# A change to a kernel

A Trainium2 kernel in Tile for eight cores. Each change is traced through the code before it is run; then its result is given, and at the end why.

## The inputs

From the reference program:

~~~python
kernel_name = 'mk_decoder_preln_d1_seqx_r4_75b89a'
~~~

The reference program's inputs, by name, type and shape, before any split over the cores:

~~~text
x: bfloat16 [4, 512, 512]
ctx_1024: bfloat16 [4, 512, 256]
L0_attn_Wq: bfloat16 [512, 2048]
L0_attn_Wk: bfloat16 [512, 128]
L0_attn_Wv: bfloat16 [512, 128]
L0_attn_Wo: bfloat16 [2048, 512]
L0_xattn_in_proj_w: bfloat16 [512, 256]
L0_xattn_conv_w: bfloat16 [512, 1, 4]
L0_xattn_conv_b: bfloat16 [512]
L0_xattn_x_proj_w: bfloat16 [48, 512]
L0_xattn_dt_proj_w: bfloat16 [512, 16]
L0_xattn_dt_proj_b: bfloat16 [512]
L0_xattn_A_log: bfloat16 [512, 16]
L0_xattn_D: bfloat16 [512]
L0_ffn_gate_w: bfloat16 [32, 512]
L0_ffn_gate_bias: bfloat16 [32]
L0_ffn_fc1_w: bfloat16 [256, 512]
L0_ffn_fc2_w: bfloat16 [512, 256]
L0_ffn_w1: bfloat16 [32, 256, 256]
L0_ffn_w2: bfloat16 [32, 256, 256]
L0_ffn_shared_up_w: bfloat16 [1024, 512]
L0_ffn_shared_down_w: bfloat16 [512, 1024]
~~~

## The kernel

This version passes the check below.

~~~python
from contextlib import ExitStack
import numpy as np
import ml_dtypes
import concourse.bass as bass
from concourse import mybir
from concourse.libnrt import get_dma_mask_from_physical, logical_to_physical_core_id
F32 = mybir.dt.float32
BF = mybir.dt.bfloat16
F16 = mybir.dt.float16
AF = mybir.ActivationFunctionType
ALU = mybir.AluOpType
PSUM = bass.MemoryType.PSUM
POOL = mybir.EngineType.Pool
PAIR = ("core_a", "core_b")
ALL = ("core_a", "core_b", "hbm")
SCALE = float(1.0 / np.sqrt(128.0))
def input_shard_spec():
    return {
        "x": (PAIR, None, None),
        "ctx_1024": (PAIR, None, None),
        "L0_ffn_w1": (ALL, None, None),
        "L0_ffn_w2": (ALL, None, None),
        "L0_ffn_shared_up_w": (ALL, None),
        "L0_ffn_shared_down_w": (None, ALL),
    }
def _route(arm, peer):
    src = arm.logical
    dst = src - src % 8 + peer
    ps = logical_to_physical_core_id(src)
    pd = logical_to_physical_core_id(dst)
    return pd % 8, arm.pa.rid, get_dma_mask_from_physical(ps, pd)
def _consts():
    eye = np.eye(128, dtype=np.float32)
    mk = np.zeros((2, 128, 2, 128), np.float32)
    mk[0, :, 0] = eye
    mk[1, :, 1] = eye
    ic = np.zeros((128, 160), np.float32)
    ic[:, 0:128] = eye
    for n in range(32):
        ic[16 + n, 128 + n] = 1
        ic[80 + n, 128 + n] = 1
    return mk, ic
def _sz(dt):
    return 4 if dt == F32 else 2
def kernel(tc, ins, outs):
    nc = tc.nc
    out = outs[0]
    x = ins["x"]
    ctx = ins["ctx_1024"]
    W = {k.split("_", 2)[2] if k.startswith("L0_") else k: v for k, v in ins.items()}
    bf = ml_dtypes.bfloat16
    mk_np, ic_np = _consts()
    hS = nc.sync.partition_id() % 2
    own = bass.ds(hS, 1)
    hV = nc.vector.partition_id() % 2
    ownV = bass.ds(hV, 1)
    with ExitStack() as st:
        P = st.enter_context(tc.tile_pool(name="P", bufs=1))
        PS = st.enter_context(tc.tile_pool(name="PS", bufs=1, space=PSUM))
        DR = st.enter_context(tc.tile_pool(name="DR", bufs=1, space=bass.MemoryType.DRAM))
        nm = [0]
        def T(shape, dt, name, off, bufs=1):
            return P.tile(shape, dt, name=name, tag=name, bufs=bufs, offset=off)
        class Region:
            def __init__(self, base, size):
                self.p, self.end = base, base + size
            def __call__(self, shape, dt, name, bufs=1):
                n = _sz(dt) * int(np.prod(shape[1:]))
                n = (n + 31) // 32 * 32
                off = self.p
                self.p += n * bufs
                assert self.p <= self.end, (name, self.p, self.end)
                if bufs > 1:
                    return lambda: T(shape, dt, name, off, bufs)
                return T(shape, dt, name, off)
        def ps(tag, bufs, shape=(128, 512), dt=F32):
            nm[0] += 1
            return PS.tile(list(shape), dt, name=f"{tag}{nm[0]}", tag=tag, bufs=bufs)
        K = 1024
        base = [0]
        def region(size):
            size = int(size)
            r = base[0]
            base[0] += size
            return r, size
        cst = region(106.75 * K)
        rW, rA, rE, rM, rD, rX = (region(k * K) for k in (16, 16, 27, 10, 24, 8))
        C = Region(*cst)
        every = C([128, 8, 5120], BF, "every")
        gpar = C([128, 2, 2, 128], F32, "gpar")
        xdr = C([112, 512], F32, "xdr")
        gath = nc.dram_tensor("gath", [2, 8, 128, 512], BF).ap()
        cc = st.enter_context(
            tc.collective(
                replica_groups=[list(range(8))],
                shared_outs=[every[:], gpar[:], xdr[:], gath],
                sems=6,
            )
        )
        s_w, s_x, s_g, s_o = cc.sems[0], cc.sems[1], cc.sems[2:4], cc.sems[4:6]
        def cnt(src, dst):
            return bin(get_dma_mask_from_physical(
                logical_to_physical_core_id(src), logical_to_physical_core_id(dst)
            )).count("1")
        def pair_send(dst, srcs, sem):
            for arm in tc.SwitchCoreId([POOL], n=128):
                r = arm.logical % 8
                tp, rid, mask = _route(arm, r ^ 1)
                cc.remote_dma(
                    dst, srcs[r % 2], remote_sem=sem, pid=tp, routing_id=rid, dma_engine_mask=mask
                )
                cc.wait_inc(sem, cnt(arm.logical ^ 1, arm.logical), acquire=[dst], expected_ns=4000)
        A = Region(rD[0] + 4 * K, 28 * K)
        D = Region(*rD)
        xnT = D([128, 4, 512], F16, "xnT")
        E = Region(*rE)
        blk = "(j two p) {0} -> two p j {1}"
        inw = A([128, 2, 256], BF, "inw")
        ctx_sb = A([128, 4, 256], BF, "ctx_sb")
        idc = C([128, 160], BF, "idc")
        xs = C([128, 2, 2, 512], BF, "xs")
        cw = C([128, 2, 4], BF, "cw")
        cb = C([128, 2], BF, "cb")
        xpw = A([48, 2, 128], BF, "xpw")
        dtw = C([128, 2, 112], BF, "dtw")
        dtb = C([128, 2], BF, "dtb")
        dpar = C([128, 2], BF, "dpar")
        alog = C([128, 2, 16], BF, "alog")
        wk = A([128, 4, 128], BF, "wk")
        wv = A([128, 4, 128], BF, "wv")
        nc.vector.memset(dtw[:], 0.0)
        nc.sync.dma_start(out=inw[:], in_=W["in_proj_w"].rearrange("(j two p) d -> two p j d", two=2, p=128)[own])
        nc.scalar.dma_start(out=ctx_sb[:], in_=ctx[0].rearrange("(b p) m -> p b m", p=128))
        nc.scalar.dma_start(out=idc[:], in_=nc.inline_tensor(ic_np.astype(bf), name="c_id")[:, :])
        nc.sync.dma_start(out=cw[:], in_=W["conv_w"].rearrange("(j two p) o t -> two p j (o t)", two=2, p=128)[own])
        nc.sync.dma_start(out=cb[:], in_=W["conv_b"].rearrange("(j two p) -> two p j", two=2, p=128)[own])
        nc.sync.dma_start(out=xpw[:], in_=W["x_proj_w"].rearrange("r (j two p) -> two r j p", two=2, p=128)[own])
        xv = x[0].rearrange("(j two p) d -> p j two d", two=2, p=128)
        for j in range(2):
            nc.scalar.dma_start(out=xs[:, j], in_=xv[:, j])
        dv = W["dt_proj_w"].rearrange("(j two p) r -> two p j r", two=2, p=128)
        nc.sync.dma_start(out=dtw[:, :, 0:16], in_=dv[own])
        nc.sync.dma_start(out=dtb[:], in_=W["dt_proj_b"].rearrange("(j two p) -> two p j", two=2, p=128)[own])
        nc.sync.dma_start(out=alog[:], in_=W["A_log"].rearrange("(j two p) n -> two p j n", two=2, p=128)[own])
        nc.sync.dma_start(out=dpar[:], in_=W["D"].rearrange("(j two p) -> two p j", two=2, p=128)[own])
        nc.sync.dma_start(out=wk[:], in_=W["Wk"].rearrange("(k p) e -> p k e", p=128))
        nc.sync.dma_start(out=wv[:], in_=W["Wv"].rearrange("(k p) e -> p k e", p=128))
        w1n = E([128, 4, 2, 256], BF, "w1n")
        w2n = E([128, 4, 2, 256], BF, "w2n")
        upn = E([128, 4, 128], BF, "upn")
        dnn = E([128, 4, 128], BF, "dnn")
        fc1n = E([128, 2, 512], BF, "fc1n")
        fc2n = E([128, 4, 256], BF, "fc2n")
        gwn = E([32, 512], BF, "gwn")
        xn = E([128, 4, 512], F16, "xn")
        gb = C([128, 32], BF, "gb")
        mk = C([128, 2, 128], F32, "mk")
        nc.sync.dma_start(out=w1n[:], in_=W["w1"].rearrange("e (a p) l -> p e a l", p=128))
        nc.sync.dma_start(out=w2n[:], in_=W["w2"].rearrange("e (a p) l -> p e a l", p=128))
        nc.sync.dma_start(out=upn[:], in_=W["shared_up_w"].rearrange("p (k d) -> p k d", k=4))
        nc.sync.dma_start(out=dnn[:], in_=W["shared_down_w"].rearrange("(k p) i -> p k i", p=128))
        WQ = W["Wq"].rearrange("(k p) e -> p k e", p=128)
        def wload(name, slot, src):
            t = T([128, 4, 512], BF, name, slot)
            nc.sync.dma_start(out=t[:], in_=src)
            return t
        WO = W["Wo"].rearrange("(k p) e -> p k e", p=128)
        wqs = [wload("wq0", rW[0], WQ[:, :, 0:512])]
        nc.sync.dma_start(out=fc1n[:], in_=W["fc1_w"].rearrange("(a p) d -> p a d", p=128))
        nc.sync.dma_start(out=fc2n[:], in_=W["fc2_w"].rearrange("(a p) d -> p a d", p=128))
        nc.sync.dma_start(out=gwn[:], in_=W["gate_w"][:, :])
        nc.sync.dma_start(out=gb[:], in_=W["gate_bias"][:].unsqueeze(0).to_broadcast([128, 32]))
        nc.sync.dma_start(out=mk[:], in_=nc.inline_tensor(mk_np, name="c_mk")[own])
        for k in range(1, 4):
            wqs.append(wload(f"wq{k}", rW[0] + 4 * K * k, WQ[:, :, 512 * k : 512 * (k + 1)]))
        wos = [None, None] + [
            wload(f"wo{k}", rA[0] + (2 + (k - 2)) * 4 * K, WO[:, 4 * k : 4 * k + 4, :]) for k in (2, 3)
        ]
        idb = idc[:, 0:128]
        idh = C([128, 128], F16, "idh")
        nc.vector.tensor_copy(idh[:], idb)
        idf = C([128, 128], F32, "idf")
        nc.gpsimd.tensor_copy(idf[:], idb)
        cbf = C([128, 2], F32, "cbf")
        nc.vector.tensor_copy(cbf[:], cb[:])
        cwf = C([128, 2, 4], F32, "cwf")
        nc.vector.tensor_copy(cwf[:], cw[:])
        mhalf = C([128, 1], F32, "mhalf")
        nc.vector.memset(mhalf[:], -0.5)
        ctxT = A([128, 2, 512], BF, "ctxT")
        inT = A([128, 2, 256], BF, "inT")
        t = ps("m", 2, (128, 2, 512), BF)
        for m in range(2):
            for b in range(4):
                nc.tensor.transpose(
                    t[:, m, b * 128 : (b + 1) * 128], ctx_sb[:, b, m * 128 : (m + 1) * 128], idb
                )
        nc.scalar.copy(ctxT[:], t[:])
        t = ps("m", 2, (128, 2, 256), BF)
        for m in range(2):
            for b in range(2):
                nc.tensor.transpose(
                    t[:, m, b * 128 : (b + 1) * 128], inw[:, b, m * 128 : (m + 1) * 128], idb
                )
        nc.vector.tensor_copy(inT[:], t[:])
        diag = A([128, 8, 128], BF, "diag")
        for e in range(2):
            for k in range(4):
                nc.vector.tensor_scalar(
                    diag[:, e * 4 + k, :], idb, cwf[:, e, k : k + 1], None, ALU.mult
                )
        xpT = A([128, 2, 112], BF, "xpT")
        nc.gpsimd.memset(xpT[:], 0.0)
        t = ps("m", 2, (128, 2, 64), BF)
        for e in range(2):
            nc.tensor.transpose(t[:, e, 0:48], xpw[:, e, :], idb[0:48, 0:48])
        nc.vector.tensor_copy(xpT[:, :, 0:48], t[:, :, 0:48])
        nc.vector.tensor_copy(xpT[:, :, 64:112], t[:, :, 0:48])
        dtT = C([112, 2, 128], BF, "dtT")
        nc.vector.tensor_copy(dtw[:, :, 64:80], dtw[:, :, 0:16])
        t = ps("m", 2, (128, 2, 128), BF)
        for j in range(2):
            nc.tensor.transpose(t[0:112, j, :], dtw[:, j, :], idb)
        nc.vector.tensor_copy(dtT[:], t[0:112, :, :])
        u = C([128, 2, 512], F32, "u")
        xh = A([128, 2, 515], BF, "xh")
        xl = A([128, 2, 515], BF, "xl")
        nc.gpsimd.memset(xh[:, :, 0:3], 0.0)
        nc.gpsimd.memset(xl[:, :, 0:3], 0.0)
        uh = A([128, 2, 512], BF, "uh")
        ul = A([128, 2, 512], BF, "ul")
        for e in range(2):
            p = ps("m", 2)
            for k in range(2):
                nc.tensor.matmul(
                    p[:], lhsT=inT[:, k, e * 128 : (e + 1) * 128], rhs=ctxT[:, k, :],
                    start=(k == 0), stop=(k == 1),
                )
            nc.scalar.copy(xh[:, e, 3:515], p[:])
            nc.vector.tensor_tensor(xl[:, e, 3:515], p[:], xh[:, e, 3:515], ALU.subtract)
            q = ps("S", 2)
            i = 0
            for k in range(4):
                for s in (xh, xl):
                    nc.tensor.matmul(
                        q[:], lhsT=diag[:, e * 4 + k, :], rhs=s[:, e, k : k + 512],
                        start=(i == 0), stop=(i == 7),
                    )
                    i += 1
            nc.scalar.activation(u[:, e, :], q[:], AF.Silu, bias=cbf[:, e : e + 1])
            nc.vector.tensor_copy(uh[:, e, :], u[:, e, :])
            nc.vector.tensor_tensor(ul[:, e, :], u[:, e, :], uh[:, e, :], ALU.subtract)
        p = ps("m", 2)
        for e in range(2):
            for k, s in enumerate((uh, ul)):
                nc.tensor.matmul(
                    p[0:112, :], lhsT=xpT[:, e, :], rhs=s[:, e, :],
                    start=(e == 0 and k == 0), stop=(e == 1 and k == 1),
                )
        xdp = A([112, 512], F32, "xdp")
        nc.scalar.copy(xdp[:], p[0:112, :])
        pair_send(xdr[:], (xdp[:], xdp[:]), s_x)
        f_s6 = C([128, 6], F32, "s6", 4)
        f_mv = C([128, 2], F32, "mv", 4)
        f_rs = C([128, 1], F32, "rs", 4)
        def ln_stats(src):
            s6, mv, rs = f_s6(), f_mv(), f_rs()
            nc.vector.bn_stats(s6[:], src)
            nc.vector.bn_aggr(mv[:], s6[:])
            nc.vector.tensor_scalar(mv[:, 1:2], mv[:, 1:2], 1e-5, None, ALU.add)
            nc.gpsimd.tensor_tensor(rs[:], mv[:, 1:2], mhalf[:], ALU.pow)
            return mv, rs
        for b in range(4):
            mv, rs = ln_stats(xs[:, b // 2, b % 2, :])
            nc.vector.tensor_scalar(
                xn[:, b, :], xs[:, b // 2, b % 2, :], mv[:, 0:1], rs[:], ALU.subtract, ALU.mult
            )
            t = ps("m", 2, (128, 4, 128), F16)
            for k in range(4):
                nc.tensor.transpose(t[:, k, :], xn[:, b, k * 128 : (k + 1) * 128], idh[:])
            nc.scalar.copy(xnT[:, :, b * 128 : (b + 1) * 128], t[:])
        xqT = C([128, 4, 2, 128], F16, "xqT")
        for j in range(2):
            nc.vector.tensor_copy(
                xqT[:, :, j : j + 1, :],
                xnT[:].rearrange("p k (j two q) -> p k j two q", j=2, two=2)[:, :, j, ownV, :],
            )
        kT = C([128, 512], F16, "kT")
        p = ps("m", 2)
        for k in range(4):
            nc.tensor.matmul(p[:], lhsT=wk[:, k, :], rhs=xnT[:, k, :], start=(k == 0), stop=(k == 3))
        nc.scalar.copy(kT[:], p[:])
        va = C([128, 4, 129], F16, "va")
        nc.gpsimd.memset(va[:, :, 128:129], 1.0)
        p = ps("m", 2)
        for b in range(4):
            for k in range(4):
                nc.tensor.matmul(
                    p[:, b * 128 : (b + 1) * 128], lhsT=xnT[:, k, b * 128 : (b + 1) * 128],
                    rhs=wv[:, k, :], start=(k == 0), stop=(k == 3),
                )
        nc.vector.tensor_copy(va[:, :, 0:128], p[:].rearrange("p (b e) -> p b e", b=4))
        mine = T([128, 5120], BF, "mine", rM[0])
        for e in range(4):
            t = ps("m", 2, (128, 1024), BF)
            for kl in range(2):
                for a in range(2):
                    nc.tensor.transpose(
                        t[:, kl * 256 + a * 128 : kl * 256 + (a + 1) * 128],
                        w1n[:, e, a, kl * 128 : (kl + 1) * 128], idb,
                    )
                    nc.tensor.transpose(
                        t[:, 512 + kl * 256 + a * 128 : 512 + kl * 256 + (a + 1) * 128],
                        w2n[:, e, a, kl * 128 : (kl + 1) * 128], idb,
                    )
            (nc.vector.tensor_copy if e % 2 else nc.scalar.copy)(mine[:, e * 1024 : (e + 1) * 1024], t[:])
        t = ps("m", 2, (128, 1024), BF)
        for k in range(4):
            nc.tensor.transpose(t[:, k * 128 : (k + 1) * 128], upn[:, k, :], idb)
            nc.tensor.transpose(t[:, 512 + k * 128 : 512 + (k + 1) * 128], dnn[:, k, :], idb)
        nc.scalar.copy(mine[:, 4096:5120], t[:])
        inc_w = cc.remote_dma_broadcast_einops(
            every[:], mine[:], remote_sem=s_w, repeat="R p f -> S p R f"
        )
        fc1T = C([128, 4, 256], BF, "fc1T")
        fc2T = C([128, 2, 512], BF, "fc2T")
        gwT = C([128, 4, 32], BF, "gwT")
        t = ps("m", 2, (128, 4, 256), BF)
        for k in range(4):
            for a in range(2):
                nc.tensor.transpose(
                    t[:, k, a * 128 : (a + 1) * 128], fc1n[:, a, k * 128 : (k + 1) * 128], idb
                )
        nc.scalar.copy(fc1T[:], t[:])
        t = ps("m", 2, (128, 2, 512), BF)
        for k in range(2):
            for a in range(4):
                nc.tensor.transpose(
                    t[:, k, a * 128 : (a + 1) * 128], fc2n[:, a, k * 128 : (k + 1) * 128], idb
                )
        nc.vector.tensor_copy(fc2T[:], t[:])
        t = ps("m", 2, (128, 4, 32), BF)
        for k in range(4):
            nc.tensor.transpose(t[:, k, :], gwn[:, k * 128 : (k + 1) * 128], idb[0:32, 0:32])
        nc.scalar.copy(gwT[:], t[:])
        xd32 = A([112, 512], F32, "xd32")
        nc.vector.tensor_tensor(xd32[:], xdp[:], xdr[:], ALU.add)
        xd = C([112, 512], BF, "xd")
        nc.vector.tensor_copy(xd[:], xd32[:])
        nc.vector.tensor_tensor(xd[64:112, :], xd32[64:112, :], xd[64:112, :], ALU.subtract)
        dtbf = C([128, 2], F32, "dtbf")
        nc.vector.tensor_copy(dtbf[:], dtb[:])
        dpf = C([128, 2], F32, "dpf")
        nc.vector.tensor_copy(dpf[:], dpar[:])
        dt = T([128, 2, 512], F32, "dt", rX[0])
        dtu = T([128, 2, 512], F32, "dtu", rX[0] + 4 * K)
        for j in range(2):
            p = ps("m", 2)
            nc.tensor.matmul(p[:], lhsT=dtT[:, j, :], rhs=xd[:], start=True, stop=True)
            nc.scalar.activation(dt[:, j, :], p[:], AF.Softplus, bias=dtbf[:, j : j + 1])
            nc.vector.tensor_tensor(dtu[:, j, :], dt[:, j, :], u[:, j, :], ALU.mult)
        aexp = C([128, 2, 16], F32, "aexp")
        nc.scalar.activation(aexp[:], alog[:], AF.Exp)
        aneg = C([128, 2, 16], F32, "aneg")
        nc.vector.tensor_scalar(aneg[:], aexp[:], -1.0, None, ALU.mult)
        for k in range(2):
            wos[k] = wload(f"wo{k}", rW[0] + 4 * K * k, WO[:, 4 * k : 4 * k + 4, :])
        f_pT = D([128, 4, 512], F16, "pT", 2)
        f_qT = D([128, 2, 256], F16, "qT", 2)
        f_o16 = D([128, 2, 2, 128], F16, "o16", 2)
        f_rc = C([128, 2, 1], F32, "rc", 4)
        oTt = D([128, 16, 256], F16, "oT")
        H = [dict() for _ in range(8)]
        def at_q(hp):
            d = H[hp]
            d["q"] = f_qT()
            wq = wqs[hp // 2]
            p = ps("m", 2)
            for a in range(2):
                for k in range(4):
                    c = (hp % 2) * 256 + a * 128
                    nc.tensor.matmul(
                        p[:, a * 256 : (a + 1) * 256], lhsT=wq[:, k, c : c + 128],
                        rhs=xqT[:, k, :, :], start=(k == 0), stop=(k == 3),
                    )
            nc.scalar.copy(d["q"][:], p[:].rearrange("p (a q) -> p a q", a=2))
        def at_s(hp, t4):
            d = H[hp]
            if t4 == 0:
                d["p"] = f_pT()
            s = ps("S", 2)
            nc.tensor.matmul(
                s[:], lhsT=kT[:, t4 * 128 : (t4 + 1) * 128], rhs=d["q"][:], start=True, stop=True
            )
            nc.scalar.activation(d["p"][:, t4, :], s[:], AF.Exp, scale=SCALE)
        def at_av(hp):
            d = H[hp]
            d["av"] = []
            for qb in range(2):
                av = ps("m", 2, (128, 2, 129))
                for a in range(2):
                    for t4 in range(4):
                        c = a * 256 + qb * 128
                        nc.tensor.matmul(
                            av[:, a, :], lhsT=d["p"][:, t4, c : c + 128], rhs=va[:, t4, :],
                            start=(t4 == 0), stop=(t4 == 3),
                        )
                d["av"].append(av)
        def at_norm(hp):
            d = H[hp]
            d["o"] = f_o16()
            for qb in range(2):
                rc = f_rc()
                av = d["av"][qb]
                nc.vector.reciprocal(rc[:], av[:, :, 128:129])
                nc.vector.tensor_tensor(
                    d["o"][:, qb, :, :], av[:, :, 0:128], rc[:].to_broadcast([128, 2, 128]), ALU.mult
                )
        def at_t(hp):
            d = H[hp]
            t = ps("m", 2, (128, 4, 128), F16)
            for a in range(2):
                for qb in range(2):
                    nc.tensor.transpose(t[:, a * 2 + qb, :], d["o"][:, qb, a, :], idh[:])
            nc.scalar.copy(
                oTt[:, 2 * hp : 2 * hp + 2, :].rearrange("p a q -> p (a q)"),
                t[:].rearrange("p a q -> p (a q)"),
            )
        E2 = Region(*rE)
        f_da = E2([128, 2, 256], F32, "da", 4)
        f_ss = E2([128, 2, 256], F32, "ss", 7)
        f_bs = E2([128, 1, 256], F32, "bs", 3)
        f_yt = lambda: T([128, 2, 256], F32, "yt", rE[0] + 8 * K + 14 * K + 3 * K)
        carry = C([128, 16, 2], F32, "carry")
        U = [dict() for _ in range(32)]
        y = [None, None]
        def lsl(i):
            c = i // 16
            return slice(c * 256, (c + 1) * 256)
        def sc_bc(i):
            u_ = [(0, i), (1, i - 2)]
            u_ = [(k, m) for k, m in u_ if 0 <= m < 32]
            bc = ps("bc", 2, (128, 2, 256))
            for k, m in u_:
                col = 128 + 16 * k + m % 16
                nc.tensor.matmul(
                    bc[:, k, :], lhsT=idc[0:112, col : col + 1].to_broadcast([112, 128]),
                    rhs=xd[:, lsl(m)], start=True, stop=True,
                )
            if i < 32:
                bs = f_bs()
                nc.scalar.copy(bs[:, 0, :], bc[:, 0, :])
                U[i]["bs"] = bs
            if i >= 2:
                U[i - 2]["c"] = bc
        def sc_da(i):
            da = f_da()
            U[i]["da"] = da
            for j in range(2):
                nc.scalar.activation(
                    da[:, j, :], dt[:, j, lsl(i)], AF.Exp, scale=aneg[:, j, i % 16 : i % 16 + 1]
                )
        def sc_db(i):
            ss = f_ss()
            U[i]["s"] = ss
            nc.gpsimd.tensor_tensor(
                ss[:], dtu[:, :, lsl(i)], U[i]["bs"][:].to_broadcast([128, 2, 256]), ALU.mult
            )
        def sc_scan(i):
            ss, da = U[i]["s"], U[i]["da"]
            for j in range(2):
                nc.vector.tensor_tensor_scan(
                    ss[:, j, :], da[:, j, :], ss[:, j, :],
                    0.0 if i < 16 else carry[:, i % 16, j : j + 1], ALU.mult, ALU.add,
                )
        def sc_carry(i):
            if i < 16:
                nc.gpsimd.tensor_copy(carry[:, i, :], U[i]["s"][:, :, 255])
        def sc_mul(i):
            ss = U[i]["s"]
            nc.vector.tensor_tensor(
                ss[:], ss[:], U[i]["c"][:, 1:2, :].to_broadcast([128, 2, 256]), ALU.mult
            )
        def sc_add(i):
            if i % 2:
                nc.gpsimd.tensor_tensor(U[i]["s"][:], U[i - 1]["s"][:], U[i]["s"][:], ALU.add)
        def sc_sum(i):
            if i % 2:
                n = i % 16
                if n == 1:
                    y[i // 16] = ps("y", 1, (128, 2, 256))
                nc.tensor.matmul(
                    y[i // 16][:], lhsT=idf[:], rhs=U[i]["s"][:], start=(n == 1), stop=(n == 15)
                )
        def step(i, extras):
            if i + 2 < 34:
                sc_bc(i + 2)
            if i + 2 < 32:
                sc_da(i + 2)
            if 0 <= i - 1 < 32:
                sc_carry(i - 1)
            if i + 1 < 32:
                sc_db(i + 1)
            if i < 32:
                sc_scan(i)
            if 0 <= i - 2 < 32:
                sc_add(i - 2)
            if 0 <= i - 1 < 32:
                sc_mul(i - 1)
            for f in extras:
                f()
            if 0 <= i - 3 < 32:
                sc_sum(i - 3)
        H0 = 2
        for hp in range(H0):
            at_q(hp)
            for t4 in range(4):
                at_s(hp, t4)
            at_av(hp)
            at_norm(hp)
            at_t(hp)
        A2 = Region(*rA)
        x1 = A2([128, 2, 512], F32, "x1")
        z = A2([128, 2, 512], F32, "z")
        x2 = A2([128, 2, 512], F32, "x2")
        f_nb = C([128, 1], F32, "nb", 2)
        OP = [None, None]
        def oproj(qb, lo, hi):
            if lo == 0:
                OP[qb] = ps("m", 2)
            for k in range(lo, hi):
                nc.tensor.matmul(
                    OP[qb][:], lhsT=oTt[:, k, qb * 128 : (qb + 1) * 128], rhs=wos[k // 4][:, k % 4, :],
                    start=(k == 0), stop=(k == 15),
                )
        LS = [None, None]
        def x1_a(qb):
            nc.vector.tensor_tensor(
                x1[:, qb : qb + 1, :], OP[qb][:].unsqueeze(1), xs[:, qb, ownV, :], ALU.add
            )
            LS[qb] = ln_stats(x1[:, qb, :])
        def x1_b(qb):
            mv, rs = LS[qb]
            nb = f_nb()
            nc.vector.tensor_scalar(nb[:], mv[:, 0:1], rs[:], -1.0, ALU.mult, ALU.mult)
            nc.scalar.activation(z[:, qb, :], x1[:, qb, :], AF.Silu, bias=nb[:], scale=rs[:])
        f_g = A2([128, 2, 2, 128], F32, "g", 2)
        def finish_scan(c):
            L = slice(c * 256, (c + 1) * 256)
            g = f_g()
            yt = f_yt()
            for j in range(2):
                nc.vector.scalar_tensor_tensor(
                    yt[:, j, :], u[:, j, L], dpf[:, j : j + 1], y[c][:, j, :], ALU.mult, ALU.add
                )
                nc.vector.tensor_tensor(
                    g[:, :, j, :], yt[:, j, :].rearrange("p (r l) -> p r l", r=2),
                    z[:, j, L].rearrange("p (r l) -> p r l", r=2), ALU.mult,
                )
            pair_send(gpar[:, c], (g[:, 1], g[:, 0]), s_g[c])
            return g
        D2 = Region(*rD)
        f_nf = D2([128, 512], F32, "nf", 1)
        f_nh = D2([128, 512], BF, "nh", 1)
        f_nl = D2([128, 512], BF, "nl", 1)
        f_nxT = D2([128, 4, 128], BF, "nxT", 2)
        f_nlT = D2([128, 4, 128], BF, "nlT", 2)
        f_hs = D2([128, 8, 128], BF, "hs", 2)
        f_rl = D2([128, 2, 2, 128], BF, "rl", 3)
        f_rw = D2([128, 2, 2, 128], BF, "rw", 2)
        f_hT = D2([128, 2, 2, 128], BF, "hT", 2)
        f_xl = D2([128, 2, 128], BF, "xlT", 2)
        f_yl = D2([128, 2, 128], BF, "ylT", 2)
        f_ob = D2([128, 512], BF, "ob", 2)
        f_cwT = D2([32, 128], BF, "cwT", 2)
        GS = {k: C([128, n], F32, "g_" + k) for k, n in
              (("ex", 32), ("sc", 32), ("sb", 32), ("m8", 32), ("gs", 8), ("g8", 8), ("pen", 4),
               ("t8", 8), ("ws", 32), ("sum", 1))}
        f_cwb = C([128, 32], BF, "cwb", 2)
        N = [dict(), dict()]
        def h_x2(j, g):
            p = ps("m", 2)
            for c in range(4):
                jj, hh = c // 2, c % 2
                pc = p[:, c * 128 : (c + 1) * 128]
                nc.tensor.matmul(pc, lhsT=g[:, hh, jj, :], rhs=mk[:, hh, :], start=True, stop=False)
                nc.tensor.matmul(pc, lhsT=gpar[:, j, jj, :], rhs=mk[:, 1 - hh, :], start=False, stop=True)
            nc.vector.tensor_tensor(x2[:, j, :], x1[:, j, :], p[:], ALU.add)
            N[j]["ln"] = ln_stats(x2[:, j, :])
        def h_nf(j):
            mv, rs = N[j]["ln"]
            nf, nh = f_nf, f_nh
            nc.vector.tensor_scalar(nf[:], x2[:, j, :], mv[:, 0:1], rs[:], ALU.subtract, ALU.mult)
            nc.scalar.copy(nh[:], nf[:])
        def h_nl(j):
            nc.vector.tensor_tensor(f_nl[:], f_nf[:], f_nh[:], ALU.subtract)
        def h_t(j, which):
            s = (f_nh, f_nl)[which]
            d = (f_nxT, f_nlT)[which]()
            N[j]["nx" if which == 0 else "nl"] = d
            t = ps("m", 2, (128, 4, 128), BF)
            for k in range(4):
                nc.tensor.transpose(t[:, k, :], s[:, k * 128 : (k + 1) * 128], idb)
            nc.scalar.copy(d[:], t[:])
        def h_gate(j):
            lg = ps("m", 2, (128, 32))
            i = 0
            for s in (N[j]["nx"], N[j]["nl"]):
                for k in range(4):
                    nc.tensor.matmul(
                        lg[:], lhsT=s[:, k, :], rhs=gwT[:, k, :], start=(i == 0), stop=(i == 7)
                    )
                    i += 1
            ex = N[j]["ex"] = GS["ex"]
            nc.scalar.activation(ex[:], lg[:], AF.Exp, scale=-1.0)
        def h_route(j):
            ex = N[j]["ex"]
            sc, sb, m8, gs, g8, pen, t8, wsl_, sm = (GS[k] for k in
                ("sc", "sb", "m8", "gs", "g8", "pen", "t8", "ws", "sum"))
            nc.vector.tensor_scalar(ex[:], ex[:], 1.0, None, ALU.add)
            nc.vector.reciprocal(sc[:], ex[:])
            nc.vector.tensor_tensor(sb[:], sc[:], gb[:], ALU.add)
            for q in range(4):
                nc.vector.max(out=m8[:, 8 * q : 8 * q + 8], in_=sb[:, 8 * q : 8 * q + 8])
            nc.vector.memset(gs[:, 4:8], -1e30)
            m83 = m8[:].rearrange("p (a b) -> p a b", a=4)
            nc.vector.tensor_tensor(gs[:, 0:4], m83[:, :, 0], m83[:, :, 1], ALU.add)
            nc.vector.max(out=g8[:], in_=gs[:])
            nc.vector.tensor_scalar(pen[:], gs[:, 0:4], g8[:, 1:2], -1e30, ALU.is_lt, ALU.mult)
            sb3 = sb[:].rearrange("p (a b) -> p a b", a=4)
            nc.vector.tensor_tensor(
                sb3, sb3, pen[:].unsqueeze(2).to_broadcast([128, 4, 8]), ALU.add
            )
            nc.vector.max(out=t8[:], in_=sb[:])
            nc.vector.scalar_tensor_tensor(wsl_[:], sb[:], t8[:, 7:8], sc[:], ALU.is_ge, ALU.mult)
            nc.vector.tensor_reduce(sm[:], wsl_[:], mybir.AxisListType.X, ALU.add)
            nc.vector.reciprocal(sm[:], sm[:])
            cwb = N[j]["cwb"] = f_cwb()
            nc.vector.tensor_scalar(cwb[:], wsl_[:], sm[:], 2.5, ALU.mult, ALU.mult)
        def h_cw(j):
            cwb = N[j]["cwb"]
            t = ps("m", 2, (128, 128), BF)
            nc.tensor.transpose(t[0:32, :], cwb[:], idb)
            cwT = f_cwT()
            nc.vector.tensor_copy(cwT[:], t[0:32, :])
            cwd = DR.tile([32, 128], BF, name=f"cwd{j}", tag=f"cwd{j}")
            nc.sync.dma_start(out=cwd[:], in_=cwT[:])
            cwbc = T([128, 32, 1, 128], BF, f"cwbc{j}", rE[0] if j else rM[0])
            nc.sync.dma_start(
                out=cwbc[:].rearrange("p a b c -> p (a b c)"),
                in_=cwd[:].rearrange("e t -> (e t)").unsqueeze(0).to_broadcast([128, 4096]),
            )
            N[j]["cw"] = cwbc
        def l_lat(j):
            xlT = N[j]["xl"] = f_xl()
            nxT = N[j]["nx"]
            p = ps("m", 2, (128, 2, 128))
            for a in range(2):
                for k in range(4):
                    nc.tensor.matmul(
                        p[:, a, :], lhsT=fc1T[:, k, a * 128 : (a + 1) * 128], rhs=nxT[:, k, :],
                        start=(k == 0), stop=(k == 3),
                    )
            nc.scalar.copy(xlT[:], p[:])
        def l_up(j, i):
            nxT = N[j]["nx"]
            if i == 0:
                N[j]["hs"] = f_hs()
            p = ps("S", 2, (128, 4, 128))
            for a in range(4):
                for k in range(4):
                    nc.tensor.matmul(
                        p[:, a, :], lhsT=every[:, i + a, 4096 + k * 128 : 4096 + (k + 1) * 128],
                        rhs=nxT[:, k, :], start=(k == 0), stop=(k == 3),
                    )
            rl = f_rl()
            r3 = rl[:].rearrange("p a b t -> p (a b) t")
            nc.scalar.activation(r3, p[:], AF.Relu)
            nc.vector.tensor_tensor(N[j]["hs"][:, i : i + 4, :], r3, r3, ALU.mult)
        def l_down(j):
            acc = N[j]["acc"] = ps("m", 2)
            for i in range(8):
                nc.tensor.matmul(
                    acc[:], lhsT=N[j]["hs"][:, i, :], rhs=every[:, i, 4608:5120], start=(i == 0), stop=False
                )
        def e_up(j, ep):
            p = ps("S", 2, (128, 2, 2, 128))
            w = every[:, ep // 2]
            xlT = N[j]["xl"]
            for e2 in range(2):
                o = ((2 * ep + e2) % 4) * 1024
                for a in range(2):
                    for k in range(2):
                        nc.tensor.matmul(
                            p[:, e2, a, :], lhsT=w[:, o + k * 256 + a * 128 : o + k * 256 + (a + 1) * 128],
                            rhs=xlT[:, k, :], start=(k == 0), stop=(k == 1),
                        )
            rl, rw, hT = f_rl(), f_rw(), f_hT()
            nc.scalar.activation(rl[:], p[:], AF.Relu)
            nc.vector.tensor_tensor(
                rw[:], rl[:], N[j]["cw"][:, 2 * ep : 2 * ep + 2].to_broadcast([128, 2, 2, 128]), ALU.mult
            )
            nc.vector.tensor_tensor(hT[:], rw[:], rl[:], ALU.mult)
            N[j][ep] = hT
        def e_down(j, ep):
            w = every[:, ep // 2]
            hT = N[j][ep]
            if ep == 0:
                N[j]["yl"] = ps("yl", 1, (128, 2, 128))
            yl = N[j]["yl"]
            for e2 in range(2):
                o = ((2 * ep + e2) % 4) * 1024 + 512
                for b in range(2):
                    for a in range(2):
                        nc.tensor.matmul(
                            yl[:, b, :], lhsT=w[:, o + a * 256 + b * 128 : o + a * 256 + (b + 1) * 128],
                            rhs=hT[:, e2, a, :], start=(ep == 0 and e2 == 0 and a == 0 and b == 0),
                            stop=(ep == 15 and e2 == 1 and a == 1), skip_group_check=True,
                        )
        ov = out.rearrange("b (j two p) d -> j b two p d", two=2, p=128)
        def tail(j):
            acc, yl = N[j]["acc"], N[j]["yl"]
            ylT, ob = f_yl(), f_ob()
            nc.scalar.copy(ylT[:], yl[:])
            for b in range(2):
                nc.tensor.matmul(
                    acc[:], lhsT=ylT[:, b, :], rhs=fc2T[:, b, :], start=False, stop=(b == 1)
                )
            nc.vector.tensor_tensor(ob[:], acc[:], x2[:, j, :], ALU.add)
            for arm in tc.SwitchCoreId([POOL, mybir.EngineType.SP], n=128):
                r = arm.logical % 8
                if r == 0:
                    cc.wait_inc(s_o[j], sum(cnt(arm.logical + q, arm.logical) for q in range(1, 8)), acquire=[gath])
                    nc.sync.dma_start(out=ov[j, 0, 0], in_=ob[:])
                    for q in range(1, 8):
                        nc.sync.dma_start(out=ov[j, q // 2, q % 2], in_=gath[j, q])
                else:
                    tp, rid, mask = _route(arm, 0)
                    cc.remote_dma(
                        gath[j, r], ob[:], remote_sem=s_o[j], pid=tp, routing_id=rid, dma_engine_mask=mask
                    )
        G = [None, None]
        X = {i: [] for i in range(40)}
        def add(i, f, *a):
            X[i].append(lambda: f(*a))
        def fin(c):
            G[c] = finish_scan(c)
        for i in range(2 * (8 - H0)):
            hp = H0 + i // 2
            if i % 2 == 0:
                add(i, at_s, hp, 0)
                add(i, at_s, hp, 1)
                if hp < 7:
                    add(i, at_q, hp + 1)
            else:
                if hp - 2 >= H0:
                    add(i, at_t, hp - 2)
                if hp - 1 >= H0:
                    add(i, at_av, hp - 1)
                add(i, at_s, hp, 2)
                add(i, at_s, hp, 3)
                if hp - 1 >= H0:
                    add(i, at_norm, hp - 1)
        b = 2 * (8 - H0)
        add(b, at_t, 6)
        add(b, at_av, 7)
        add(b, at_norm, 7)
        add(b + 1, oproj, 0, 0, 8)
        add(b + 1, at_t, 7)
        add(b + 2, oproj, 0, 8, 16)
        add(b + 2, x1_a, 0)
        add(b + 3, oproj, 1, 0, 8)
        add(b + 3, x1_b, 0)
        add(b + 4, oproj, 1, 8, 16)
        add(b + 4, x1_a, 1)
        add(b + 5, x1_b, 1)
        F = max(19, b + 6)
        add(F, fin, 0)
        F += 3
        add(F, lambda: h_x2(0, G[0]))
        add(F + 1, h_nf, 0)
        add(F + 2, h_nl, 0)
        add(F + 2, h_t, 0, 0)
        add(F + 2, h_t, 0, 1)
        add(F + 3, h_gate, 0)
        add(F + 3, h_route, 0)
        add(F + 3, lambda: cc.wait_inc(s_w, inc_w, acquire=[every[:]]))
        add(F + 3, l_lat, 0)
        add(F + 4, h_cw, 0)
        add(F + 4, l_up, 0, 0)
        add(F + 5, l_up, 0, 4)
        add(F + 6, l_down, 0)
        ne = 0
        for i in range(F + 7, 35):
            add(i, e_up, 0, ne)
            if ne:
                add(i, e_down, 0, ne - 1)
            ne += 1
        with tc.manual_schedule(engines={
            mybir.EngineType.PE, mybir.EngineType.Activation, mybir.EngineType.DVE, POOL,
        }):
            at_q(H0)
            sc_bc(0)
            sc_da(0)
            sc_bc(1)
            sc_da(1)
            sc_db(0)
            for i in range(35):
                step(i, X[i])
            fin(1)
        for ep in range(ne, 16):
            e_up(0, ep)
            e_down(0, ep - 1)
        e_down(0, 15)
        tail(0)
        h_x2(1, G[1])
        h_nf(1)
        h_nl(1)
        h_t(1, 0)
        h_t(1, 1)
        h_gate(1)
        h_route(1)
        h_cw(1)
        l_lat(1)
        l_up(1, 0)
        l_up(1, 4)
        l_down(1)
        for ep in range(16):
            e_up(1, ep)
            if ep:
                e_down(1, ep - 1)
        e_down(1, 15)
        tail(1)
~~~

## The check

Each version is built for the chip and then run in the instruction-level simulator with its race detector on. The run must end, and the outputs must be finite and agree with the reference within bounds. A version can fail by a data race, a semaphore race, a deadlock, NaN or inf, wrong values, a read of memory that it has not written, or a refusal by the build. The simulator fills memory that was never written with NaN and refuses most reads of bytes that still belong to an earlier tile. Tile gives a tile its slot at its first write; tiles of one tag take their slots in the order in which the code first writes them, while other ready work may be reordered; a deadlock over slots is found when the kernel is built.

## Change 1, to the kernel above

~~~diff
--- before.py
+++ after.py
@@ -165,17 +165,12 @@
             nc.sync.dma_start(out=t[:], in_=src)
             return t
         WO = W["Wo"].rearrange("(k p) e -> p k e", p=128)
-        wqs = [wload("wq0", rW[0], WQ[:, :, 0:512])]
+        wqs = [wload(f"wq{k}", rW[0] + 4 * K * k, WQ[:, :, 512 * k : 512 * (k + 1)]) for k in (0, 1)]
         nc.sync.dma_start(out=fc1n[:], in_=W["fc1_w"].rearrange("(a p) d -> p a d", p=128))
         nc.sync.dma_start(out=fc2n[:], in_=W["fc2_w"].rearrange("(a p) d -> p a d", p=128))
         nc.sync.dma_start(out=gwn[:], in_=W["gate_w"][:, :])
         nc.sync.dma_start(out=gb[:], in_=W["gate_bias"][:].unsqueeze(0).to_broadcast([128, 32]))
         nc.sync.dma_start(out=mk[:], in_=nc.inline_tensor(mk_np, name="c_mk")[own])
-        for k in range(1, 4):
-            wqs.append(wload(f"wq{k}", rW[0] + 4 * K * k, WQ[:, :, 512 * k : 512 * (k + 1)]))
-        wos = [None, None] + [
-            wload(f"wo{k}", rA[0] + (2 + (k - 2)) * 4 * K, WO[:, 4 * k : 4 * k + 4, :]) for k in (2, 3)
-        ]
         idb = idc[:, 0:128]
         idh = C([128, 128], F16, "idh")
         nc.vector.tensor_copy(idh[:], idb)
@@ -203,12 +198,44 @@
                     t[:, m, b * 128 : (b + 1) * 128], inw[:, b, m * 128 : (m + 1) * 128], idb
                 )
         nc.vector.tensor_copy(inT[:], t[:])
+        u = C([128, 2, 512], F32, "u")
+        xh = A([128, 2, 515], BF, "xh")
+        xl = A([128, 2, 515], BF, "xl")
+        nc.gpsimd.memset(xh[:, :, 0:3], 0.0)
+        nc.gpsimd.memset(xl[:, :, 0:3], 0.0)
+        uh = A([128, 2, 512], BF, "uh")
+        ul = A([128, 2, 512], BF, "ul")
+        xin = []
+        for e in range(2):
+            p = ps("m", 2)
+            xin.append(p)
+            for k in range(2):
+                nc.tensor.matmul(
+                    p[:], lhsT=inT[:, k, e * 128 : (e + 1) * 128], rhs=ctxT[:, k, :],
+                    start=(k == 0), stop=(k == 1),
+                )
         diag = A([128, 8, 128], BF, "diag")
         for e in range(2):
             for k in range(4):
                 nc.vector.tensor_scalar(
                     diag[:, e * 4 + k, :], idb, cwf[:, e, k : k + 1], None, ALU.mult
                 )
+        for e in range(2):
+            p = xin[e]
+            nc.scalar.copy(xh[:, e, 3:515], p[:])
+            nc.vector.tensor_tensor(xl[:, e, 3:515], p[:], xh[:, e, 3:515], ALU.subtract)
+            q = ps("S", 2)
+            i = 0
+            for s in (xh, xl):
+                for k in range(4):
+                    nc.tensor.matmul(
+                        q[:], lhsT=diag[:, e * 4 + k, :], rhs=s[:, e, k : k + 512],
+                        start=(i == 0), stop=(i == 7),
+                    )
+                    i += 1
+            nc.scalar.activation(u[:, e, :], q[:], AF.Silu, bias=cbf[:, e : e + 1])
+            nc.vector.tensor_copy(uh[:, e, :], u[:, e, :])
+            nc.vector.tensor_tensor(ul[:, e, :], u[:, e, :], uh[:, e, :], ALU.subtract)
         xpT = A([128, 2, 112], BF, "xpT")
         nc.gpsimd.memset(xpT[:], 0.0)
         t = ps("m", 2, (128, 2, 64), BF)
@@ -222,34 +249,6 @@
         for j in range(2):
             nc.tensor.transpose(t[0:112, j, :], dtw[:, j, :], idb)
         nc.vector.tensor_copy(dtT[:], t[0:112, :, :])
-        u = C([128, 2, 512], F32, "u")
-        xh = A([128, 2, 515], BF, "xh")
-        xl = A([128, 2, 515], BF, "xl")
-        nc.gpsimd.memset(xh[:, :, 0:3], 0.0)
-        nc.gpsimd.memset(xl[:, :, 0:3], 0.0)
-        uh = A([128, 2, 512], BF, "uh")
-        ul = A([128, 2, 512], BF, "ul")
-        for e in range(2):
-            p = ps("m", 2)
-            for k in range(2):
-                nc.tensor.matmul(
-                    p[:], lhsT=inT[:, k, e * 128 : (e + 1) * 128], rhs=ctxT[:, k, :],
-                    start=(k == 0), stop=(k == 1),
-                )
-            nc.scalar.copy(xh[:, e, 3:515], p[:])
-            nc.vector.tensor_tensor(xl[:, e, 3:515], p[:], xh[:, e, 3:515], ALU.subtract)
-            q = ps("S", 2)
-            i = 0
-            for k in range(4):
-                for s in (xh, xl):
-                    nc.tensor.matmul(
-                        q[:], lhsT=diag[:, e * 4 + k, :], rhs=s[:, e, k : k + 512],
-                        start=(i == 0), stop=(i == 7),
-                    )
-                    i += 1
-            nc.scalar.activation(u[:, e, :], q[:], AF.Silu, bias=cbf[:, e : e + 1])
-            nc.vector.tensor_copy(uh[:, e, :], u[:, e, :])
-            nc.vector.tensor_tensor(ul[:, e, :], u[:, e, :], uh[:, e, :], ALU.subtract)
         p = ps("m", 2)
         for e in range(2):
             for k, s in enumerate((uh, ul)):
@@ -257,7 +256,7 @@
                     p[0:112, :], lhsT=xpT[:, e, :], rhs=s[:, e, :],
                     start=(e == 0 and k == 0), stop=(e == 1 and k == 1),
                 )
-        xdp = A([112, 512], F32, "xdp")
+        xdp = T([112, 512], F32, "xdp", rW[0] + 8 * K)
         nc.scalar.copy(xdp[:], p[0:112, :])
         pair_send(xdr[:], (xdp[:], xdp[:]), s_x)
         f_s6 = C([128, 6], F32, "s6", 4)
@@ -300,6 +299,26 @@
                     rhs=wv[:, k, :], start=(k == 0), stop=(k == 3),
                 )
         nc.vector.tensor_copy(va[:, :, 0:128], p[:].rearrange("p (b e) -> p b e", b=4))
+        xd32 = A([112, 512], F32, "xd32")
+        nc.vector.tensor_tensor(xd32[:], xdp[:], xdr[:], ALU.add)
+        xd = C([112, 512], BF, "xd")
+        nc.vector.tensor_copy(xd[:], xd32[:])
+        nc.vector.tensor_tensor(xd[64:112, :], xd32[64:112, :], xd[64:112, :], ALU.subtract)
+        dtbf = C([128, 2], F32, "dtbf")
+        nc.vector.tensor_copy(dtbf[:], dtb[:])
+        dpf = C([128, 2], F32, "dpf")
+        nc.vector.tensor_copy(dpf[:], dpar[:])
+        dt = T([128, 2, 512], F32, "dt", rX[0])
+        dtu = T([128, 2, 512], F32, "dtu", rX[0] + 4 * K)
+        for j in range(2):
+            p = ps("m", 2)
+            nc.tensor.matmul(p[:], lhsT=dtT[:, j, :], rhs=xd[:], start=True, stop=True)
+            nc.scalar.activation(dt[:, j, :], p[:], AF.Softplus, bias=dtbf[:, j : j + 1])
+            nc.vector.tensor_tensor(dtu[:, j, :], dt[:, j, :], u[:, j, :], ALU.mult)
+        aexp = C([128, 2, 16], F32, "aexp")
+        nc.scalar.activation(aexp[:], alog[:], AF.Exp)
+        aneg = C([128, 2, 16], F32, "aneg")
+        nc.vector.tensor_scalar(aneg[:], aexp[:], -1.0, None, ALU.mult)
         mine = T([128, 5120], BF, "mine", rM[0])
         for e in range(4):
             t = ps("m", 2, (128, 1024), BF)
@@ -343,28 +362,14 @@
         for k in range(4):
             nc.tensor.transpose(t[:, k, :], gwn[:, k * 128 : (k + 1) * 128], idb[0:32, 0:32])
         nc.scalar.copy(gwT[:], t[:])
-        xd32 = A([112, 512], F32, "xd32")
-        nc.vector.tensor_tensor(xd32[:], xdp[:], xdr[:], ALU.add)
-        xd = C([112, 512], BF, "xd")
-        nc.vector.tensor_copy(xd[:], xd32[:])
-        nc.vector.tensor_tensor(xd[64:112, :], xd32[64:112, :], xd[64:112, :], ALU.subtract)
-        dtbf = C([128, 2], F32, "dtbf")
-        nc.vector.tensor_copy(dtbf[:], dtb[:])
-        dpf = C([128, 2], F32, "dpf")
-        nc.vector.tensor_copy(dpf[:], dpar[:])
-        dt = T([128, 2, 512], F32, "dt", rX[0])
-        dtu = T([128, 2, 512], F32, "dtu", rX[0] + 4 * K)
-        for j in range(2):
-            p = ps("m", 2)
-            nc.tensor.matmul(p[:], lhsT=dtT[:, j, :], rhs=xd[:], start=True, stop=True)
-            nc.scalar.activation(dt[:, j, :], p[:], AF.Softplus, bias=dtbf[:, j : j + 1])
-            nc.vector.tensor_tensor(dtu[:, j, :], dt[:, j, :], u[:, j, :], ALU.mult)
-        aexp = C([128, 2, 16], F32, "aexp")
-        nc.scalar.activation(aexp[:], alog[:], AF.Exp)
-        aneg = C([128, 2, 16], F32, "aneg")
-        nc.vector.tensor_scalar(aneg[:], aexp[:], -1.0, None, ALU.mult)
-        for k in range(2):
-            wos[k] = wload(f"wo{k}", rW[0] + 4 * K * k, WO[:, 4 * k : 4 * k + 4, :])
+        with tc.manual_schedule(engines={mybir.EngineType.SP}):
+            for k in (2, 3):
+                wqs.append(wload(f"wq{k}", rW[0] + 4 * K * k, WQ[:, :, 512 * k : 512 * (k + 1)]))
+            wos = [None, None] + [
+                wload(f"wo{k}", rA[0] + k * 4 * K, WO[:, 4 * k : 4 * k + 4, :]) for k in (2, 3)
+            ]
+            for k in range(2):
+                wos[k] = wload(f"wo{k}", rW[0] + 4 * K * k, WO[:, 4 * k : 4 * k + 4, :])
         f_pT = D([128, 4, 512], F16, "pT", 2)
         f_qT = D([128, 2, 256], F16, "qT", 2)
         f_o16 = D([128, 2, 2, 128], F16, "o16", 2)
@@ -511,7 +516,7 @@
                 f()
             if 0 <= i - 3 < 32:
                 sc_sum(i - 3)
-        H0 = 2
+        H0 = 0
         for hp in range(H0):
             at_q(hp)
             for t4 in range(4):
~~~

### Trace

1. Hunks in order.
 - wq loads: wq0 and wq1 are loaded early at `rW[0]` and `rW[0]+4K`. The early loads of wq2, wq3, wo2 and wo3 go.
 - Conv block (`u`, `xh`, `xl`, `uh`, `ul`) moves above `xpT`/`dtT`. The input projections of both e are issued first into two "m" tiles kept in `xin`, and the `k`/`s` loops are swapped.
 - `xdp` moves from region A to `rW[0]+8K`.
 - The `xd32`/`xd`/`dt`/`dtu`/`aexp`/`aneg` block moves from after `gwT` to before `mine`.
 - wq2, wq3, wo2, wo3, wo0 and wo1 load inside `manual_schedule` on SP.
 - `H0` goes from 2 to 0. This shifts `b`, `F`, `ne` and every entry of `X`.

2. `xin`: are two "m" tiles held at once legal? The tag has 2 slots. p0 and p1 are written by 4 matmuls, and between them and the loop that reads them only `diag` (VectorE, SBUF) intervenes. No third "m" tile is first written until `t = ps("m", 2, (128, 2, 64), BF)`, and `nc.scalar.copy(xh...)` and the `xl` subtract come before it. `q` is on "S", and the yl, y and bc tags are separate: 2+2+2+1+1 = 8 banks. This closes.

3. Swapped conv loops: `i` still runs 0..7, with start at 0 and stop at 7, over the same eight products. Only the summation order differs. The columns `k : k + 512` reach 515, the width of `xh`, and columns 0:3 are memset beforehand. Values hold to rounding.

4. Region A in bytes: inw 1024, ctx_sb 2048, xpw 512, wk 1024, wv 1024, ctxT 2048, inT 1024, xh 2080, xl 2080, uh 2048, ul 2048, diag 2048, xpT 448, xd32 2048. The sum is 21504 against 28672, so no assertion fires. xd32 lies at 19456..21504 of A, which is `rD`+23552..25600. It overlaps `dt` at `rX[0]` = `rD`+24576. Is `dt` written while xd32 is live? xd32's last reader is the subtract into `xd[64:112, :]`. The matmul feeding `dt` reads `xd` after it, so the release precedes the write.

5. `xdp` at `rW[0]+8K` takes 2 KiB of the slot that wq2 uses later. wq2 is now written after xdp in code order and has to wait for xdp's readers: `pair_send` and the xd32 add. Both are issued before the SP block and neither needs anything from it. `xdr` is acquired by `cc.wait_inc(sem, ..., acquire=[dst], ...)` in `pair_send`, ahead of its earlier reading point.

6. SP order: wq2, wq3, wo2, wo3, wo0, wo1. wo2 and wo3 sit at `rA+8K` and `rA+12K`, as before. wo0 waits for wq0, read last by `at_q(1)`; wo1 waits for wq1, read last by `at_q(3)`. With H0 = 0, `at_q(0)` runs before the steps, `at_q(1)` at step 0 and `at_q(3)` at step 4. wq2 is needed by `at_q(4)` at step 6 and is ahead of wo0 on SP. No circle here.

7. Attention under H0 = 0: `range(16)`. i=0: at_s(0,0), at_s(0,1), at_q(1). i=1: at_s(0,2), at_s(0,3). i=2: at_s(1,0), at_s(1,1), at_q(2), whose qT takes the slot of q0, last read at i=1. i=3: at_av(0), at_s(1,2), at_s(1,3), at_norm(0). i=15: at_t(5), at_av(6), at_s(7,2), at_s(7,3), at_norm(6). Then `b = 2 * (8 - H0)` = 16: at_t(6), at_av(7) and at_norm(7) at 16, at_t(7) at 17. Every head reaches `oTt` before oproj(0,8,16) at 18.

8. The later entries: x1_a(0) at 18, x1_b(0) at 19, x1_a(1) at 20, x1_b(1) at 21. `F = max(19, b + 6)` = max(19, 22) = 22, where H0 = 2 gave max(19, 18) = 19. So `fin(0)` moves from step 19 to step 22. h_x2 is at 25 and e_up runs from step 32, so `ne` is 3 and `range(ne, 16)` takes up the rest.

9. Does the move of `fin(0)` touch the tag "y"? `y[i // 16] = ps("y", 1, (128, 2, 256))` has one slot. `sc_sum(i - 3)` handles unit 1 at step 4 (first write of y[0]), unit 15 at step 18 (stop), and unit 17 at step 20, where n = 1 creates y[1] and writes it. y[0] is read only in `finish_scan(0)`: `y[c][:, j, :]` in the `scalar_tensor_tensor` on VectorE. At the old step 19 that read preceded step 20. Now it comes at step 22, after y[1]'s first write in code order.

10. PE at step 20, `sc_sum(17)`, must wait until y[0]'s slot is released, which needs VectorE's `finish_scan(0)`. Can VectorE arrive there while PE is stopped? The engines PE, Activation, DVE and Pool are all inside `tc.manual_schedule`, so their code order stands. Step 20's oproj(1,8,16) is an extra, issued before sc_sum(17), so x1_a(1) can run. sc_mul(20) in step 21 reads the bc from `sc_bc(22)`, issued at step 20's start, so it can run as well.

11. Step 22 on VectorE: scan(22), then `sc_mul(i - 1)` = sc_mul(21), and only then the extras with `fin(0)`. sc_mul(21) reads `U[21]["c"]`, set by `sc_bc(23)` through `U[i - 2]["c"] = bc`. `sc_bc(23)` is issued when i + 2 = 23, that is step 21, so on PE it follows sc_sum(17) of step 20. The Trainium skill's TensorE page says matmuls start and complete in program order, and only weight loads are pulled ahead. sc_bc(23) therefore cannot pass the stopped matmul.

12. The circle: sc_sum(17) waits for the release of y[0] by finish_scan(0); finish_scan(0) stands behind sc_mul(21) on VectorE; sc_mul(21) waits for sc_bc(23); sc_bc(23) stands behind sc_sum(17) on PE. Could another slot serve y[1]? `bufs` for the tag is 1, so none can. Could the pool hand the slot over early, giving wrong data instead? The release depends on all accessors of y[0], including the later reads, so the write is held.

13. Remaining places: g's second slot over wo3 is written at step 22, after oproj's last read. `mine` and the weight broadcast are unaffected by the moved block.

14. Forecast: the moved loads, conv block and xdp close on their lines. The H0 change places the only reader of y[0] two steps after the one-slot tag is claimed again, on engines held to code order. The circle is certain on every schedule, and a deadlock over slots should be found when the kernel is built.

Verdict before the run: it deadlocks (chance of passing: 3 in 100).

### Result

The version deadlocked.

~~~text
concourse.bass_interp.DeadlockException: Deadlock detected!
Tile y116_1559 (needed by I-1560, InstMatmult from kernel.py::497) is waiting for a slot of tag 'y' of pool 'PS' (bufs=1); all of that tag's slots are held by y49_931.
If the tiles on a line above must be live at the same time, raise bufs= for their tag or give some of them another tag.
Core 0, ins I-1562, InstMatmult from kernel.py::451 deadlocked waiting for instruction I-1560, InstMatmult from kernel.py::497 to start in instruction I-1562
Core 0, ins I-1563, InstMatmult from kernel.py::451 deadlocked waiting for instruction I-1562, InstMatmult from kernel.py::451 to start in instruction I-1563
Core 0, ins I-1565, InstTensorCopy from kernel.py::457 deadlocked waiting for instruction I-1563, InstMatmult from kernel.py::451 to complete in instruction I-1565
Core 0, ins I-1565, InstTensorCopy from kernel.py::457 deadlocked waiting for instruction I-1562, InstMatmult from kernel.py::451 to complete in instruction I-1565
Core 0, ins I-1567, InstActivation from kernel.py::465 deadlocked waiting for instruction I-1565, InstTensorCopy from kernel.py::457 to start in instruction I-1567
Core 0, ins I-1568, InstActivation from kernel.py::465 deadlocked waiting for instruction I-1567, InstActivation from kernel.py::465 to start in instruction I-1568
Core 0, ins I-1577, InstActivation from kernel.py::551 deadlocked waiting for instruction I-1568, InstActivation from kernel.py::465 to start in instruction I-1577
Core 0, ins I-1579, InstMatmult from kernel.py::451 deadlocked waiting for instruction I-1563, InstMatmult from kernel.py::451 to start in instruction I-1579
Core 0, ins I-1580, InstMatmult from kernel.py::451 deadlocked waiting for instruction I-1579, Ins
~~~

## Trying a fix

Steps 9 to 12 found this fault. The message agrees: y116_1559 is y[1], wanted by I-1560 in `sc_sum(17)`, while y49_931 is y[0] in the one slot of tag 'y'. A repair must read y[0] before step 20. The product with `z` cannot move, since `x1_b(1)` runs at step 21, so only the PSUM read moves.

~~~diff
--- before.py
+++ after.py
@@ -551,12 +551,17 @@
             nc.scalar.activation(z[:, qb, :], x1[:, qb, :], AF.Silu, bias=nb[:], scale=rs[:])
         f_g = A2([128, 2, 2, 128], F32, "g", 2)
+        YT = [None, None]
+        def read_y(c):
+            L = slice(c * 256, (c + 1) * 256)
+            yt = YT[c] = f_yt()
+            for j in range(2):
+                nc.vector.scalar_tensor_tensor(
+                    yt[:, j, :], u[:, j, L], dpf[:, j : j + 1], y[c][:, j, :], ALU.mult, ALU.add
+                )
         def finish_scan(c):
             L = slice(c * 256, (c + 1) * 256)
             g = f_g()
-            yt = f_yt()
+            yt = YT[c]
             for j in range(2):
-                nc.vector.scalar_tensor_tensor(
-                    yt[:, j, :], u[:, j, L], dpf[:, j : j + 1], y[c][:, j, :], ALU.mult, ALU.add
-                )
                 nc.vector.tensor_tensor(
                     g[:, :, j, :], yt[:, j, :].rearrange("p (r l) -> p r l", r=2),
@@ -781,4 +786,5 @@
         add(b + 5, x1_b, 1)
         F = max(19, b + 6)
+        add(19, read_y, 0)
         add(F, fin, 0)
         F += 3
@@ -813,4 +819,5 @@
             for i in range(35):
                 step(i, X[i])
+            read_y(1)
             fin(1)
         for ep in range(ne, 16):
~~~

At step 19 VectorE reads y[0] after its stop in step 18 and before `sc_sum(17)` of step 20, so the slot is free without `z`. `yt` now lives from step 19 to 22 in its own 2 KiB at the end of rE; `read_y(1)` comes after its last use. No byte or PSUM bank is added. The remaining risk is a fault in the moved blocks or late steps that the deadlock hid. Chance of passing: 88 in 100.

The patched version passed the check.

The pass confirms that reading y[0] at step 19 frees the slot in time, with `H0 = 0` and every moved block kept; the patched version was not run on a chip. It cures the fault: the read itself moves, and no bank or wait is added by hand. It gives up only space in time, since the one `yt` slot stays held from step 19 to step 22. No moved hunk was tested alone. The sentence above that a repair must read y[0] before step 20 is too strict: the extras of step 20 are issued before `sc_sum(17)`, so by the code a read among them would also come ahead of the claim.

## Why change 1 failed

The deciding rule is one slot plus issue in code order: the next tile of a one-slot tag is first written only after the old tile's last read, so on engines that `tc.manual_schedule` holds to code order neither that read nor anything queued ahead of it may depend on work queued behind that write. It comes from `bufs` of 1 in the code and from the run. Before the change `H0 = 2` gave `F` = 19, one step ahead of the claim at step 20.

On a chip. The build stops while the instructions are being ordered, so no program exists and nothing reaches a chip.

The trace in hindsight. Steps 8 to 12 decided it, and they hold.

Step 13 is false in "g's second slot over wo3 is written at step 22". Both g slots, 2048 bytes each at `rA`+12288 to 16384, lie over wo3. Step 22 writes the first g tile, and the second comes from `fin(1)` after the loop; its conclusion holds, since oproj ends at step 20.

The doubts closed over `xin`, `xdp`, xd32 and the wq/wo loads are supported by the patched version passing with those lines unchanged.

To carry over. When a constant shifts a software-pipelined schedule inside `tc.manual_schedule`, recompute for each one-slot PSUM tag the step of the old tile's last read and the step of the next tile's first write. Then check whether anything ahead of that read on its engine depends on work queued behind that write.
